# A change to a kernel

A Trainium2 kernel in raw Bass. Each change is traced through the code before it is run; then its result is given, and at the end why.

## The inputs

From the reference program:

~~~python
kernel_name = 'mk_cond_resid_d4_seqx_r8_c07b4d'
~~~

The reference program's inputs, by name, type and shape:

~~~text
x: float32 [32, 32, 256]
itok_B_1_198: int32 [32]
itok_B_0_6: int32 [32]
itok_Bx257_0_4111: int32 [32, 257]
itok_B_37_3939: int32 [32]
itok_B_0_15: int32 [32]
L0_cond_weights: float32 [200, 32, 32]
L1_cond_W: float32 [256, 256]
L1_cond_A: float32 [8, 16, 256]
L1_cond_Bm: float32 [8, 256, 16]
L1_cond_scalings: float32 [8]
L2_cond_Wq: float32 [256, 256]
L2_cond_Wk: float32 [128, 256]
L2_cond_Wv: float32 [128, 256]
L2_cond_Wo: float32 [256, 256]
L2_cond_q_norm_scale: float32 [32]
L2_cond_k_norm_scale: float32 [32]
L2_cond_k_blocks: float32 [4112, 4, 16, 32]
L2_cond_v_blocks: float32 [4112, 4, 16, 32]
L3_cond_W: float32 [16, 256, 256]
L3_cond_b: float32 [16, 256]
~~~

## The kernel

This version passes the check below. Parts that the changes do not touch are left out, as marked.

~~~python
from contextlib import ExitStack
import numpy as np
import concourse.bass as bass
from concourse import mybir
from concourse.alu_op_type import AluOpType as ALU
ACT = mybir.ActivationFunctionType
AX = mybir.AxisListType
F32 = mybir.dt.float32
BF16 = mybir.dt.bfloat16
I32 = mybir.dt.int32
P = 128
B, T, D = 32, 32, 256
KC = D // P
B4 = P // T
NT = B // B4
H, G, HD = 8, 4, 32
GS = H // G
KV = G * HD
BLOCK, WINDOW, NBLK = 16, 128, 257
SLOTS = 257
NPOOL = 16 * NBLK
SCALE = float(D) ** -0.5
EPS = 1e-6
THETA = 10000.0
ADAPTERS, RANK = 8, 16
EXPERTS = 16
NCOND = 200
KEYS = 160
KB = KEYS - P
WB = 11
WROWS = WB * BLOCK
NU = 3
FLAT = B * WB
NW = 3
NWI = B * NW
NEW0 = 0
WIN0 = NEW0 + B * T
NROWS = WIN0 + NU * P * BLOCK
BIG = 1e30
TURN, PV = 6, 7
KEEP_O, PROJECT, KEEP_X3, LAYER3, RESULT = (PV + i for i in (1, 1, 2, 2, 3))
TAIL = RESULT + 1
AHEAD = 10
FIRST = 8
X2_STEP = (1, 3, 6)
TWO_PI_HI = 6.28125
TWO_PI_MID = 0.0019350051879882812
TWO_PI_LO = 2 * np.pi - TWO_PI_HI - TWO_PI_MID
ROUND = 12582912.0
PI_SAFE = 3.1415925
EARLY = ("unit_seq", "unit_blk", "unit_row", "wr_seq", "wr_blk", "wr_row", "in_tile", "quad", "inv")
LATE = ("ident",)
class Columns:
    def __init__(self):
        p = np.arange(P)
        r = lambda a: np.broadcast_to(np.asarray(a, np.float32), (P, len(a)))
        c = lambda a: np.asarray(a, np.float32).reshape(P, -1)
        half = HD // 2
        inv = (np.float32(1.0) / np.power(np.float32(THETA), np.arange(half, dtype=np.float32) / np.float32(half)))
        parts = {
# ... lines 61 to 88 left out
def program(nc, x, cond, adapter_idx, table, kv_lens, expert_ids, W0, W1, A1, B1, s1, Wq, Wk, Wv, Wo, q_norm, k_norm,
# ... lines 90 to 92 left out
    def sb(name, shape, dt=F32):
        return ctx.enter_context(nc.sbuf_tensor(name, shape, dt))
    def sem(name):
        return ctx.enter_context(nc.semaphore(name))
    with ctx:
        kv_rows = nc.dram_tensor("kv_rows", [NROWS, 2 * KV], F32).ap()
        cst = sb("cst", [P, cols.width])
        def C(name, parts=P, a=0, b=None):
            lo, hi = cols.at[name]
            return cst[0:parts, lo + a:(hi if b is None else lo + b)]
# ... lines 103 to 111 left out
        BKV, BQ = natA, sb("BQ", [P, D])
        AT = sb("AT", [P, KC, P])
        BT = sb("BT", [P, D])
# ... lines 115 to 169 left out
        kvA_own = sb("kvA", [P, B // 2, 2 * KV])
        over_blkp = blkp[:, :, :].rearrange("p i c -> p (i c)").rearrange("p (b c) -> p b c", c=2 * KV)
        kvA = lambda b, c: kvA_own[:, b, c] if b < B // 2 else over_blkp[:, b - B // 2, c]
        kvB_own = sb("kvB", [P, NT // 2, 2 * KV])
        VBD = xin[:, 0:4, :].rearrange("p n c -> p (n c)").rearrange("p (g b c) -> p g b c", g=2, b=B4)
        kvB = lambda g, c: kvB_own[:, g, c] if g < NT // 2 else xin[:, g, c]
        KT = sb("KT", [P, 2, B4, KEYS])
        QT = sb("QT", [P, NT, B4, GS * T])
        S = sb("S", [P, 2, 2, KEYS])
        pr = sb("pr", [P, 2, 2, B4, KEYS])
        prB = sb("prB", [P, 2, 2, B4, KB])
# ... lines 181 to 183 left out
        PTA = sb("PTA", [P, 3, 2, P])
        wo_s = PTA[:, 0:2, :, :].rearrange("p c u r -> p c (u r)")
        PTB = sb("PTB", [P, 2, 2, P])
        oT = sb("oT", [P, 2, B4, GS, T])
        x3T = sb("x3T", [P, 2, KC, P])
        NE = 8
        We_own = sb("We", [P, NE // 2, KC, D])
        over_kvn = kvn[:, :, :].rearrange("p n c -> p (n c)").rearrange("p (e c o) -> p e c o", e=NE // 2, c=KC)
        We = lambda b: (We_own if b % NE < NE // 2 else over_kvn)[:, b % (NE // 2), :, :]
        be = sb("be", [P, 2, D])
        res = nat[:, :, 0, :]
        over_kvA = kvA_own[:, :, :].rearrange("p b c -> p (b c)").rearrange("p (i c) -> p i c", i=2)
        flat = lambda t: t.rearrange("p i c -> p (i c)")
        blk_src = [blk[:, 0, :], blk[:, 1, :], blk[:, 2, :], over_kvA[:, 1, :],
                   flat(QT[:, :, :, :].rearrange("p n b c -> p n (b c)")), flat(We_own[:, :, :, :].rearrange("p e c o -> p e (c o)"))]
        window = [flat(blkp[:, :, :]), flat(blk[:, 0:2, :]), flat(blkp[:, :, :])]
        bank = [ctx.enter_context(nc.psum_tensor(f"bank{i}", [P, 512], F32)) for i in range(8)]
# ... lines 201 to 225 left out
        s_ss, s_rt2, s_nstep, s_kready, s_qready = (
            sem(n) for n in ("sums_ready", "roots_ready", "norm_step", "k_ready", "q_ready"))
        s_hi, s_dist, s_mask = sem("middles_ready"), sem("distances_ready"), sem("masks_ready")
        dist = lambda g: pr[:, g, 0, :, :] if g < 2 else \
            nat[:, g % 2, 1:4, :].rearrange("p m d -> p (m d)")[:, 0:B4 * KEYS].rearrange("p (b r) -> p b r", r=KEYS)
        s_kvA = [sem(f"kvA_loaded{i}") for i in range(B)]
        s_kvB = [sem(f"kvB_loaded{i}") for i in range(NT)]
        s_kt, s_kta, s_ktb = sem("k_turned"), sem("kA_kept"), sem("kB_kept")
        s_qtr, s_qt = sem("q_turned"), sem("qT_kept")
        s_vbd = sem("v_diagonal_ready")
        s_sc, s_mx, s_exp, s_ri, s_pn = (sem(n) for n in (
            "scores_ready", "max_ready", "exp_ready", "inverse_ready", "probs_ready"))
        s_pt, s_pts, s_pv, s_ot = sem("probs_turned"), sem("probs_kept"), sem("pv_done"), sem("o_kept")
        s_wo, s_x3, s_l3, s_res = sem("wo_done"), sem("x3_kept"), sem("layer3_done"), sem("result_ready")
        s_we = [sem(f"expert_loaded{i}") for i in range(NE)]
        s_be = [sem(f"expert_bias_loaded{i}") for i in range(2)]
        s_out = [sem(f"output_written{i}") for i in range(2)]
        turned_mix = xaT[0:T, :].rearrange("c (d n q) -> c n q d", n=NT, q=B4)
        mix_part = lambda h, q: (mix[T * q:T * q + T, 4 * h:4 * h + 4, T * q:T * q + T], turned_mix[:, 4 * h:4 * h + 4, q, :])
        k_heads = lambda h: kvn[:, 4 * h:4 * h + 4, 0:KV].rearrange("p n (h e) -> p n h e", e=HD)
        q_heads = lambda h: qn[:, 4 * h:4 * h + 4, :].rearrange("p n (h e) -> p n h e", e=HD)
        of_half = lambda t, h: t[:, 4 * h:4 * h + 4, :].rearrange("p n (h e) -> p n h e", e=HD)
        k_sq, k_sin = (lambda h: of_half(ksq, h)), (lambda h: of_half(ksn, h))
        q_sq = lambda h: of_half(xin, h)
        q_cos, q_sin = (lambda h: qcs[:, :, :].rearrange("p n (h e) -> p n h e", e=HD)), \
            (lambda h: qsn[:, :, :].rearrange("p n (h e) -> p n h e", e=HD))
        table_of = lambda j, k, h, nh: rot[:, j, k, 4 * h:4 * h + 4, :].unsqueeze(2).broadcast_to([P, 4, nh, HD])
        turned = lambda m: m // B4 * (B4 + 1) + m % B4 + 2
        block = ctx.enter_context(nc.Block())
        pool_k = k_blocks.rearrange("n g o d -> n (g o d)")
        pool_v = v_blocks.rearrange("n g o d -> n (g o d)")
        LOADS = [(u, kv) for u in range(NU) for kv in range(2)]
        UNIT_OF = [(b * WB + WB - 1) // P for b in range(B)]
        Q_BANK, Q_STEP = (5, 6, 1, 1), (10, 14)
        def permutation(i):
            u, kv = LOADS[i]
            src = blk_src[i].rearrange("p (g o d) -> p g o d", g=G, o=BLOCK)
            return src, window[u].rearrange("p (o k g d) -> p k g o d", o=BLOCK, k=2, g=G)[:, kv, :, :, :]
        out_rows = out.rearrange("b t d -> (b t) d").rearrange("(n p) d -> n p d", p=P)
        @block.sync
        def _(sp):
            sp.dma_start(cond_i[:, :], cond.unsqueeze(1)).then_inc(s_cond, 16)
            sp.dma_start(lens_i[:, 0:B], kv_lens.partition_broadcast(P)).then_inc(s_lens, 16)
            sp.dma_start(cst[:, 0:cols.early], consts[:, 0:cols.early]).then_inc(s_cst0, 16)
            sp.dma_start(nat[:, :, 0, :], W1.rearrange("(c p) d -> p c d", p=P)).then_inc(s_w1, 16)
            for j in range(2):
                sp.dma_start(xin[:, 4 * j:4 * j + 4, :],
                             x.rearrange("b c t -> (b c) t").rearrange("(n p) t -> p n t", p=P)[:, 4 * j:4 * j + 4, :]) \
                    .then_inc(s_x, 16)
            sp.dma_start(nat[:, 0, 2, :], Wk).then_inc(s_kvw, 16)
            sp.dma_start(nat[:, 1, 2, :], Wv).then_inc(s_kvw, 16)
            sp.dma_start(nat[:, :, 1, :], Wq.rearrange("(c p) d -> p c d", p=P)).then_inc(s_qw, 16)
            def write_window(u, parts):
                for kv in range(2):
                    sp.wait_ge(s_perm[2 * u + kv], 1)
                r0 = WIN0 + u * P * BLOCK
                dst = kv_rows[r0:r0 + P * BLOCK, :].rearrange("(p o) c -> p (o c)", o=BLOCK)
                w = BLOCK * 2 * KV // parts
                for q in range(parts):
                    sp.dma_start(dst[:, q * w:(q + 1) * w], window[u][:, q * w:(q + 1) * w]).then_inc(s_winw[u], 16)
            write_window(0, 1)
            write_window(1, 1)
            for h in range(2):
                sp.wait_ge(s_kready, h + 1)
                r0 = NEW0 + 4 * h * P
                sp.dma_start(kv_rows[r0:r0 + 4 * P, :].rearrange("(j p) c -> p j c", p=P),
                             kvn[:, 4 * h:4 * h + 4, :]).then_inc(s_neww, 16)
            for b in range(FIRST):
                sp.wait_ge(s_kvA[b], 16)
            write_window(2, 4)
            sp.wait_ge(s_ids, 16)
            def expert(b):
                g = b // B4
                if b >= NE:
                    sp.wait_ge(s_l3, (b - NE) // B4 + 1)
                if g >= 2 and b % B4 == 0:
                    sp.wait_ge(s_res, g - 1)
                if b == NE // 2:
                    sp.wait_ge(s_neww, 32)
                e = sp.value_load(ids_i[0:1, b:b + 1], min_val=0, max_val=EXPERTS - 1)
                sp.dma_start(We(b), W3[bass.ds(e, 1), :, :].rearrange("e (c p) o -> p (e c) o", p=P)) \
                    .then_inc(s_we[b % NE], 16)
                sp.dma_start(be[T * (b % B4):T * (b % B4) + T, g % 2, :],
                             b3[bass.ds(e, 1), :].rearrange("e o -> (e o)").partition_broadcast(T)).then_inc(s_be[g % 2], 16)
            for b in range(NE):
                expert(b)
            nxt = NE
            for g in range(NT):
                while nxt < B and (nxt - NE) // B4 <= g and not (nxt % B4 == 0 and nxt // B4 - 1 > g):
                    expert(nxt)
                    nxt += 1
                sp.wait_ge(s_res, g + 1)
                sp.dma_start(out_rows[g], res[:, g % 2, :]).then_inc(s_out[g % 2], 16)
            assert nxt == B
            for j in range(2):
                sp.wait_ge(s_out[j], 16 * NT // 2)
        @block.gpsimd
        def _(pool):
# ... lines 324 to 331 left out
            def link(ins):
                steps[0] += 1
                ins.then_inc(s_astep, 1)
                pool.wait_ge(s_astep, steps[0])
# ... lines 336 to 344 left out
            ptt(ang[:, :, 0, :], pos[:, :].unsqueeze(2).broadcast_to([P, NT, HD // 2]),
                C("inv").unsqueeze(1).broadcast_to([P, NT, HD // 2]), ALU.mult).then_inc(s_an, 1)
            pool.wait_ge(s_tidx, 1)
            table_1 = table.rearrange("b s -> (b s)").unsqueeze(1)
            for u in range(4):
                n = P if u < NU else NWI
                pool.indirect_dma_start(out=tab_i[0:n, u:u + 1], out_offset=None, in_=table_1,
                                        in_offset=bass.IndirectOffsetOnAxis(ap=tidx_i[0:n, u:u + 1], axis=0)).then_inc(s_tab[u], 16)
            def load_blocks(i):
                u, kv = LOADS[i]
                pool.wait_ge(s_tab[u], 16)
                pool.indirect_dma_start(out=blk_src[i], out_offset=None, in_=(pool_k, pool_v)[kv],
                                        in_offset=bass.IndirectOffsetOnAxis(ap=tab_i[:, u:u + 1], axis=0)).then_inc(s_bl[i], 16)
# ... lines 358 to 365 left out
            for oc in range(KC):
                pool.tensor_copy(wo_s[:, oc, :].rearrange("p (s g d) -> p g s d", s=GS, g=G),
                                 nat[:, oc, 3, :].rearrange("p (g s d) -> p g s d", g=G, s=GS)).then_inc(s_wop, 1)
            landed = [0]
            written = lambda b: kv_rows[0:WIN0 + (UNIT_OF[b] + 1) * P * BLOCK, :]
            def windows(b):
                while landed[0] <= UNIT_OF[b]:
                    pool.wait_ge(s_winw[landed[0]], (16, 16, 64)[landed[0]])
                    landed[0] += 1
            def gather_b(g):
                if g == NT // 2:
                    pool.wait_ge(s_ss, 4)
                windows(B4 * g + B4 - 1)
                pool.indirect_dma_start(out=kvB(g, slice(0, 2 * KV)), out_offset=None, in_=written(B4 * g + B4 - 1),
                                        in_offset=bass.IndirectOffsetOnAxis(ap=rowB[:, g:g + 1], axis=0)) \
                    .then_inc(s_kvB[g], 16)
            def gather_a(b):
                if b % B4 == 0:
                    gather_b(b // B4)
                if b == B // 4:
                    pool.wait_ge(s_perm[3], 1)
                if b == B // 2:
                    pool.wait_ge(s_winw[2], 64)
                windows(b)
                pool.indirect_dma_start(out=kvA(b, slice(0, 2 * KV)), out_offset=None, in_=written(b),
                                        in_offset=bass.IndirectOffsetOnAxis(ap=rowA[:, b:b + 1], axis=0)).then_inc(s_kvA[b], 16)
            pool.wait_ge(s_rowi, 5)
            pool.wait_ge(s_neww, 32)
            for b in range(FIRST):
                gather_a(b)
            nxt = FIRST
            for n in range(B + 2):
                if n % B4 == 3 and n // B4 < NT:
                    g = n // B4
                    pool.wait_ge(s_kvB[g], 16)
                    if g == 0:
                        pool.wait_ge(s_ss, 4)
                    if g >= 2:
                        pool.wait_ge(s_pv, B4 * (g - 1))
                    pool.tensor_tensor(VBD[:, g % 2, :, :],
                                       kvB(g, slice(KV, 2 * KV)).unsqueeze(1).broadcast_to([P, B4, KV]),
                                       C("quad").unsqueeze(2).broadcast_to([P, B4, KV]), ALU.mult).then_inc(s_vbd, 1)
                if n >= 2:
                    k = n - 2
                    pool.wait_ge(s_ri, k + 1)
                    pool.tensor_tensor(prB[:, k // B4 % 2, :, k % B4, :], pr[:, k // B4 % 2, :, k % B4, P:KEYS],
                                       ri[:, k % 8, :].unsqueeze(2).broadcast_to([P, 2, KB]), ALU.mult).then_inc(s_pb, 1)
                while nxt < min(B, n + AHEAD):
                    gather_a(nxt)
                    nxt += 1
        @block.scalar
        def _(act):
            act.dma_start(cst[:, cols.early:], consts[:, cols.early:]).then_inc(s_cst, 16)
            act.dma_start(natA[:, :], A1.rearrange("n r d -> (n r) d")).then_inc(s_ab, 16)
            for oc in range(KC):
                act.dma_start(natB[:, oc, :].rearrange("p (n r) -> p n r", r=RANK),
                              B1[:, oc * P:(oc + 1) * P, :].rearrange("n o r -> o n r")).then_inc(s_ab, 16)
            act.dma_start(adp_i[:, :], adapter_idx.partition_broadcast(P)).then_inc(s_adp, 16)
# ... lines 424 to 429 left out
            act.activation(warm[:, 0:1], eps[:, 0:1], ACT.Sin)
            def keep(nth, dst, src):
                act.wait_ge(s_wt, nth)
                act.copy(dst, src).then_inc(s_wtA, 1)
            square = lambda j: bank[j][:, :].rearrange("p (c o) -> p c o", c=2)
            def distance(g, j):
                act.activation(dist(g)[:, j, :], C("iota", P, 0, KEYS), ACT.Square, bias=hi[:, B4 * g + j:B4 * g + j + 1]) \
                    .then_inc(s_dist, 1)
            def distances(g):
                act.wait_ge(s_hi, 1)
                for j in range(B4):
                    distance(g, j)
            def keep_x1(h):
                for c in range(KC):
                    act.wait_ge(s_l0, 2 * h + c + 1)
                    act.copy(x1T[:, c, 512 * h:512 * h + 512], bank[((5, 6), (4, 0))[h][c]][:, :]).then_inc(s_x1A, 1)
            act.wait_ge(s_mixz, 1)
            act.wait_ge(s_mixt, 1)
            for h in range(2):
                for q in (1, 3):
                    dst, src = mix_part(h, q)
                    act.copy(dst, src).then_inc(s_mixA, 1)
            keep(1, AT[:, :, :], bank[3][:, 0:D].rearrange("p (c o) -> p c o", c=KC))
            keep(2, WkvT[:, :, :], square(0))
            act.wait_ge(s_wt, 3)
            for kc in range(KC):
                act.copy(WqT[:, kc, :, :].rearrange("p s (g d) -> p s g d", g=G),
                         bank[2][:, kc * D:(kc + 1) * D].rearrange("p (g s d) -> p s g d", g=G, s=GS)).then_inc(s_wtA, 1)
            for u in range(4):
                n = P if u < NU else NWI
                act.wait_ge(s_tab[u], 16)
                act.copy(tab[0:n, u:u + 1], tab_i[0:n, u:u + 1]).then_inc(s_tabf, 1)
            for u in range(4):
                n = P if u < NU else NWI
                act.wait_ge(s_tabf, u + 1)
                act.activation(diag[0:n, u, 0:n], C("ident", n, 0, n), ACT.Copy, scale=tab[0:n, u:u + 1]).then_inc(s_diag, 1)
# ... lines 466 to 469 left out
            def permute(i):
                src, dst = permutation(i)
                act.wait_ge(s_bl[i], 16)
                if i == 2:
                    for j in range(2):
                        act.wait_ge(s_perm[j], 1)
                if i == 4:
                    act.wait_ge(s_winw[0], 16)
                act.copy(dst, src).then_inc(s_perm[i], 1)
            permute(0)
            permute(1)
# ... lines 481 to 483 left out
            def keep_kv(t):
                act.wait_ge(s_kvp, t + 1)
                b_ = bank[1 + t][:, :].rearrange("p (j c) -> p j c", j=2)
                act.copy(kvn[:, 2 * t:2 * t + 2, :], b_).then_inc(s_kvk, 1)
                act.activation(ksq[:, 2 * t:2 * t + 2, :], b_[:, :, 0:KV], ACT.Square).then_inc(s_kvk, 1)
            def root_k(h):
                act.wait_ge(s_ss, h + 1)
                act.activation(rstdk[:, 4 * h:4 * h + 4, :], ssk[:, 4 * h:4 * h + 4, :], ACT.Sqrt,
                               bias=eps[:, 0:1], scale=1.0 / HD).then_inc(s_rt2, 1)
            def keep_qn(t):
                act.wait_ge(s_qp, t + 1)
                if t == 0:
                    act.wait_ge(s_perm[2], 1)
                b_ = bank[(5, 6, 0, 7)[t]][:, :].rearrange("p (j c) -> p j c", j=2)
                act.copy(qn[:, 2 * t:2 * t + 2, :], b_).then_inc(s_qk, 1)
                act.activation(xin[:, 2 * t:2 * t + 2, :], b_, ACT.Square).then_inc(s_qk, 1)
            def root_q(h):
                act.wait_ge(s_ss, h + 3)
                act.activation(rstd[:, 4 * h:4 * h + 4, :], ssq[:, 4 * h:4 * h + 4, :], ACT.Sqrt,
                               bias=eps[:, 0:1], scale=1.0 / HD).then_inc(s_rt2, 1)
            def keep_x2(k):
                act.wait_ge(s_l1, k + 1)
                act.copy(x2T[:, k % 2, 512 * (k // 2):512 * (k // 2) + 512], bank[(0, 7)[k % 2]][:, :]).then_inc(s_x2, 1)
# ... lines 507 to 530 left out
            act.activation(warm[:, 1:2], eps[:, 0:1], ACT.Exp)
            def keep_q(i):
                act.wait_ge(s_qtr, i + 1)
                if i == 0:
                    act.wait_ge(s_perm[4], 1)
                for j in range(2):
                    act.copy(QT[:, 2 * i + j, :, :].rearrange("p b (s t) -> p s b t", s=GS),
                             bank[Q_BANK[i]][:, j * D:j * D + D].rearrange("p (s b t) -> p s b t", s=GS, b=B4)).then_inc(s_qt, 1)
            def keep_ka(g):
                act.wait_ge(s_kt, 2 * g + 1)
                if g >= 2:
                    act.wait_ge(s_sc, 2 * B4 * (g - 1))
                act.copy(KT[:, g % 2, :, 0:P], bank[1][:, :].rearrange("p (b r) -> p b r", b=B4)).then_inc(s_kta, 1)
            def keep_kb(g):
                act.wait_ge(s_kt, 2 * g + 2)
                if g >= 2:
                    act.wait_ge(s_sc, 2 * B4 * (g - 1))
                act.copy(KT[:, g % 2, :, P:KEYS], bank[1][:, 0:P].rearrange("p (b r) -> p b r", b=B4)).then_inc(s_ktb, 1)
            def keep_probs(seq):
                g, j = divmod(seq, B4 + 1)
                act.wait_ge(s_pt, seq + 1)
                if j == 0:
                    if g >= 2:
                        act.wait_ge(s_pv, B4 * (g - 1))
                    dst = PTB[:, g % 2, :, :]
                else:
                    m = B4 * g + j - 1
                    if m >= 3:
                        act.wait_ge(s_pv, m - 2)
                    dst = PTA[:, m % 3, :, :]
                act.copy(dst, bank[5 + seq % 2][:, 0:2 * P].rearrange("p (u r) -> p u r", u=2)).then_inc(s_pts, 1)
            keep_q(0)
            keep_q(1)
            keep_x2(0)
            keep_ka(0)
            keep_kb(0)
            for n in range(B + TURN):
                if n < B:
                    act.wait_ge(s_mx, 2 * n + 2)
                    if n >= 2 * B4:
                        m = n - 2 * B4
                        act.wait_ge(s_pt, turned(m))
                        act.wait_ge(s_pb, m + 1)
                    for u in range(2):
                        act.activation(pr[:, n // B4 % 2, u, n % B4, :], S[:, n % 2, u, :], ACT.Exp,
                                       bias=nb[:, n % 4, u:u + 1], scale=-1.0,
                                       accum_out=rs[:, n % 8, u:u + 1]).then_inc(s_exp, 1)
                if n in X2_STEP:
                    keep_x2(1 + X2_STEP.index(n))
                if n % B4 == 1 and n // B4 + 1 < NT:
                    keep_ka(n // B4 + 1)
                if n % B4 == 2 and n // B4 + 1 < NT:
                    keep_kb(n // B4 + 1)
                if n in Q_STEP:
                    keep_q(2 + Q_STEP.index(n))
                g = n // B4 + 2
                if g < NT:
                    if g >= 4 and n % B4 == 0:
                        act.wait_ge(s_mask, g - 1)
                    distance(g, n % B4)
                m = n - TURN
                if m >= 0:
                    if m % B4 == 0:
                        keep_probs(turned(m) - 2)
                    keep_probs(turned(m) - 1)
        @block.vector
        def _(dve):
            ix = [0]
            def step(ins):
                ix[0] += 1
                ins.then_inc(s_ix, 1)
                dve.wait_ge(s_ix, ix[0])
            tt, ts, stt, cp = dve.tensor_tensor, dve.tensor_scalar, dve.scalar_tensor_tensor, dve.tensor_copy
            dve.wait_ge(s_lens, 16)
            dve.wait_ge(s_set, 3)
            step(cp(lens[:, :], lens_i[:, :]))
            step(ts(first[:, :], lens[:, :], float(WINDOW - 1), 0.0, ALU.subtract, ALU.max))
            step(cp(first_i[:, :], first[:, :]))
# ... lines 609 to 632 left out
            def masks(g):
                dve.wait_ge(s_dist, B4 * (g + 1))
                ts(mask[:, B4 * g:B4 * g + B4, :], dist(g), (WINDOW / 2) ** 2, -BIG, ALU.is_ge, ALU.mult).then_inc(s_mask, 1)
            nstep = [0]
            def nlink(ins):
                nstep[0] += 1
                ins.then_inc(s_nstep, 1)
                dve.wait_ge(s_nstep, nstep[0])
            def norm_rotate(j, h, nh, heads, sq, cosp, sinp, ss, rr, kept, scaled, sin_done, done):
                def sums():
                    dve.wait_ge(s_kvk if j else s_qk, kept)
                    dve.tensor_reduce(ss[:, 4 * h:4 * h + 4, :], sq, AX.X, ALU.add).then_inc(s_ss, 1)
                def scale():
                    dve.wait_ge(s_rt2, h + 1 if j else h + 3)
                    nlink(dve.reciprocal(rr[:, 4 * h:4 * h + 4, :], rr[:, 4 * h:4 * h + 4, :]))
                    tt(heads, heads, rr[:, 4 * h:4 * h + 4, :].unsqueeze(3).broadcast_to([P, 4, nh, HD]), ALU.mult).then_inc(scaled, 1)
                def cosines():
                    dve.wait_ge(scaled, h + 1)
                    nlink(tt(cosp, heads, table_of(j, 0, h, nh), ALU.mult))
                def sines():
                    tt(sinp, heads, table_of(j, 1, h, nh), ALU.mult).then_inc(sin_done, 1)
                def add_halves():
                    e0, e1 = slice(0, HD // 2), slice(HD // 2, HD)
                    dve.wait_ge(sin_done, h + 1)
                    tt(heads[:, :, :, e0], cosp[:, :, :, e0], sinp[:, :, :, e1], ALU.add).then_inc(s_nstep, 1)
                    tt(heads[:, :, :, e1], cosp[:, :, :, e1], sinp[:, :, :, e0], ALU.add).then_inc(s_nstep, 1)
                    nstep[0] += 2
                    dve.wait_ge(s_nstep, nstep[0])
                    dve.sem_inc(done, 1)
# ... lines 662 to 666 left out
            SUMS, BY_ROOT, COS, SIN, ADD = range(5)
# ... lines 668 to 696 left out
            def scale_down(h):
                dve.wait_ge(s_xa, h + 1)
                tt(xaT[:, 512 * h:512 * h + 512].rearrange("p (b t) -> p b t", t=T),
                   bank[5 + h][:, :].rearrange("p (b t) -> p b t", t=T),
                   amask[:, 16 * h:16 * h + 16].unsqueeze(2).broadcast_to([P, 16, T]), ALU.mult).then_inc(s_xas, 1)
# ... lines 702 to 730 left out
            def rotations(j):
                for k in range(2):
                    for hf in range(2):
                        e = slice(HD // 2 * hf, HD // 2 * hf + HD // 2)
                        tt(rot[:, j, k, :, e], trig[:, :, 1 - k, :],
                           ns[:, j, k, e].unsqueeze(1).broadcast_to([P, NT, HD // 2]), ALU.mult).then_inc(s_rt, 1)
            dve.wait_ge(s_tr, 1)
            rotations(1)
# ... lines 739 to 766 left out
            def normalise(n):
                dve.wait_ge(s_exp, 2 * n + 2)
                dve.reciprocal(ri[:, n % 8, :], rs[:, n % 8, :]).then_inc(s_ri, 1)
                dve.wait_ge(s_ri, n + 1)
                for u in range(2):
                    e_ = pr[:, n // B4 % 2, u, n % B4, 0:P]
                    ts(e_, e_, ri[:, n % 8, u:u + 1], None, ALU.mult).then_inc(s_pn, 1)
            for n in range(B + TAIL):
                if n < B:
                    if n % B4 == 0:
                        dve.wait_ge(s_mask, n // B4 + 1)
                    if n >= 2:
                        dve.wait_ge(s_exp, 2 * n - 2)
                    for u in range(2):
                        dve.wait_ge(s_sc, 2 * n + u + 1)
                        dve.tensor_tensor_reduce(S[:, n % 2, u, :], bank[2 + (2 * n + u) % 3][:, 0:KEYS], mask[:, n, :],
                                                 -SCALE, 3e38, ALU.add, ALU.min, nb[:, n % 4, u:u + 1]).then_inc(s_mx, 1)
                k = n - KEEP_X3
                if 0 <= k < B and k % B4 == B4 - 1:
                    g = k // B4
                    dve.wait_ge(s_wo, g + 1)
                    if g == 0:
                        dve.wait_ge(s_x2, 4)
                    if g >= 2:
                        dve.wait_ge(s_l3, g - 1)
                    tt(x3T[:, g % 2, :, :], bank[7][:, 0:D].rearrange("p (c r) -> p c r", c=KC),
                       x2T[:, :, g * P:(g + 1) * P], ALU.add).then_inc(s_x3, 1)
                k = n - KEEP_O
                if 0 <= k < B and k % B4 == B4 - 1:
                    g = k // B4
                    dve.wait_ge(s_pv, k + 1)
                    if g >= 2:
                        dve.wait_ge(s_wo, g - 1)
                    cp(oT[:, g % 2, :, :, :].rearrange("p b s t -> p b (s t)"),
                       bank[0][:, 0:D].rearrange("p (b c) -> p b c", b=B4)).then_inc(s_ot, 1)
                if 2 <= n < B + 2:
                    normalise(n - 2)
                if 1 <= n <= 4:
                    q_part[1][n]()
                if n % B4 == 1 and n // B4 >= 1 and n // B4 + 1 < NT:
                    masks(n // B4 + 1)
                k = n - RESULT
                if 0 <= k < B and k % B4 == B4 - 1:
                    g = k // B4
                    dve.wait_ge(s_l3, g + 1)
                    dve.wait_ge(s_be[g % 2], 16 * B4 * (g // 2 + 1))
                    if g >= 2:
                        dve.wait_ge(s_out[g % 2], 16 * (g // 2))
                    tt(res[:, g % 2, :], bank[7][:, D:2 * D], be[:, g % 2, :], ALU.add).then_inc(s_res, 1)
        @block.tensor
        def _(pe):
            mm, tr = pe.matmul, pe.transpose
            pe.wait_ge(s_cst, 16)
            def turn_square(j, src, m, waits):
                for s, v in waits:
                    pe.wait_ge(s, v)
                for kc in range(KC):
                    for oc in range(KC):
                        c0 = kc * D + oc * P
                        i_ = tr(bank[j][:, c0:c0 + P], src[:, oc, m, kc * P:(kc + 1) * P], ident)
                i_.then_inc(s_wt, 1)
            def mix_down(h):
                pe.wait_ge(s_mix, 2 * h + 2)
                pe.wait_ge(s_mixA, 2 * h + 2)
                if h == 0:
                    pe.wait_ge(s_x, 32)
                else:
                    pe.wait_ge(s_wtA, 2)
                for c in range(KC):
                    for t in range(4):
                        i_ = mm(bank[(5, 6, 4, 0)[2 * h + c]][:, t * P:(t + 1) * P], xin[:, 4 * h + t, c * P:(c + 1) * P],
                                mix[:, 4 * h + t, :], start=True, stop=True)
                    i_.then_inc(s_l0, 1)
            def down(h):
                pe.wait_ge(s_x1A, 2 * (h + 1))
                pe.wait_ge(s_wtA, 1)
                for kc in range(KC):
                    i_ = mm(bank[5 + h][:, :], AT[:, kc, :], x1T[:, kc, 512 * h:512 * h + 512], start=(kc == 0), stop=(kc == KC - 1))
                i_.then_inc(s_xa, 1)
            def broadcast_blocks():
                pe.wait_ge(s_diag, 4)
                pe.wait_ge(s_set, 3)
                for u in range(4):
                    n = min(P, FLAT - u * P) if u < NU else NWI
                    c0 = u * P if u < NU else FLAT
                    i_ = mm(bank[7][0:NWI, c0:c0 + n], ones[0:n, 0:NWI], diag[0:n, u, 0:n], start=True, stop=True)
                i_.then_inc(s_brd, 1)
            def count_overwrites():
                pe.wait_ge(s_inr, 2)
                mm(bank[7][0:NWI, 448:448 + BLOCK], later[0:NWI, :], wr[0:NWI, 2, :], start=True, stop=True).then_inc(s_cnt, 1)
            def find_new_rows():
                pe.wait_ge(s_val, 1)
                hits = hit[0:NWI, :].rearrange("p (b j) -> p b j", j=WB)
                for j in range(WB):
                    i_ = mm(bank[7][0:B, j * BLOCK:(j + 1) * BLOCK], hits[:, :, j], wr[0:NWI, 3, :], start=True, stop=True)
                i_.then_inc(s_nrow, 1)
            def compose(j, at, src):
                for dc in range(KC):
                    for oc in range(KC):
                        mm(bank[j][:, dc * D:(dc + 1) * D], nat[:, oc, 0, dc * P:(dc + 1) * P], src(oc),
                           start=(oc == 0), stop=(oc == KC - 1))
                for oc in range(KC):
                    i_ = mm(bank[at][:, 0:D], natB[:, oc, :], src(oc), start=(oc == 0), stop=(oc == KC - 1))
                i_.then_inc(s_wt, 1)
            def layer1(k):
                oc, h = k % 2, k // 2
                if k == 0:
                    pe.wait_ge(s_wtA, 10)
                if k < 2:
                    pe.wait_ge(s_qk, NT)
                else:
                    pe.wait_ge(s_x2, k - 1)
                o = bank[(0, 7)[k % 2]]
                for kc in range(KC):
                    mm(o[:, :], W1T[:, kc, oc * P:(oc + 1) * P], x1T[:, kc, 512 * h:512 * h + 512], start=(kc == 0), stop=False)
                mm(o[:, :], BT[:, oc * P:(oc + 1) * P], xaT[:, 512 * h:512 * h + 512], start=False, stop=True).then_inc(s_l1, 1)
            def project_kv(i):
                if i % 2 == 0:
                    pe.wait_ge(s_xas, i // 2 + 1)
                for t in (2 * i, 2 * i + 1):
                    o = bank[1 + i][:, (t % 2) * D:(t % 2) * D + D]
                    for kc in range(KC):
                        mm(o, x1T[:, kc, t * P:(t + 1) * P], WkvT[:, kc, :], start=(kc == 0), stop=False)
                    i_ = mm(o, xaT[:, t * P:(t + 1) * P], BKV[:, :], start=False, stop=True)
                i_.then_inc(s_kvp, 1)
            def project_q(i):
                if i == 0:
                    pe.wait_ge(s_wtA, 8)
                if i == 3:
                    pe.wait_ge(s_rowi, 5)
                for t in (2 * i, 2 * i + 1):
                    o = bank[(5, 6, 0, 7)[i]][:, (t % 2) * D:(t % 2) * D + D]
                    for kc in range(KC):
                        mm(o, x1T[:, kc, t * P:(t + 1) * P], WqT[:, kc, :, :].rearrange("p s c -> p (s c)"), start=(kc == 0), stop=False)
                    i_ = mm(o, xaT[:, t * P:(t + 1) * P], BQ[:, :], start=False, stop=True)
                i_.then_inc(s_qp, 1)
            def turn_rows():
                pe.wait_ge(s_rowf, 1)
                tr(bank[7][:, 200:200 + B], rows[:, 1, 0:P], ident[0:B, 0:B])
                tr(bank[7][0:KB, 240:240 + B], rows[:, 1, P:KEYS], ident[0:B, 0:B]).then_inc(s_rowT, 1)
# ... lines 907 to 938 left out
            pe.wait_ge(s_wop, KC)
            for s in range(GS):
                for oc in range(KC):
                    c0 = s * D + oc * P
                    i_ = tr(bank[3][:, c0:c0 + P],
                            wo_s[:, oc, s * KV:(s + 1) * KV], ident)
            i_.then_inc(s_wt, 1)
            project_q(2)
            project_q(3)
            def turn_q(i):
                pe.wait_ge(s_qready, i // 2 + 1)
                for j in range(2):
                    for c in range(GS):
                        i_ = tr(bank[Q_BANK[i]][:, j * D + c * P:j * D + c * P + P],
                                qn[:, 2 * i + j, c * KV:(c + 1) * KV], ident)
                i_.then_inc(s_qtr, 1)
            def turn_ka(g):
                if g >= 1:
                    pe.wait_ge(s_ktb, g)
                else:
                    pe.wait_ge(s_wtA, 11)
                for i, n in enumerate(Q_STEP):
                    if g == n // B4 + 2:
                        pe.wait_ge(s_qt, 2 * (i + 3))
                for j in range(B4):
                    b = B4 * g + j
                    pe.wait_ge(s_kvA[b], 16)
                    i_ = tr(bank[1][:, j * P:(j + 1) * P], kvA(b, slice(0, KV)), ident)
                i_.then_inc(s_kt, 1)
            def turn_kb(g):
                pe.wait_ge(s_kta, g + 1)
                pe.wait_ge(s_kvB[g], 16)
                tr(bank[1][:, 0:P], kvB(g, slice(0, KV)), ident).then_inc(s_kt, 1)
            def scores(n):
                g, j = divmod(n, B4)
# ... lines 974 to 976 left out
                    pe.wait_ge(s_qt, g + 1)
                for u in range(2):
                    i = 2 * n + u
                    if i >= 3:
                        pe.wait_ge(s_mx, i - 2)
                    for k in range(2):
                        h = slice(HD * (2 * u + k), HD * (2 * u + k) + HD)
                        i_ = mm(bank[2 + i % 3][GS * T * k:GS * T * k + GS * T, 0:KEYS], QT[h, g, j, :], KT[h, g % 2, j, :],
                                start=True, stop=True)
                    i_.then_inc(s_sc, 1)
            def turn_probs(seq):
                g, j = divmod(seq, B4 + 1)
                if j == 0:
                    pe.wait_ge(s_pb, B4 * (g + 1))
                else:
                    pe.wait_ge(s_pn, 2 * (B4 * g + j))
                if seq >= 2:
                    pe.wait_ge(s_pts, seq - 1)
                else:
                    pe.wait_ge(s_qt, 4)
                for u in range(2):
                    src = prB[:, g % 2, u, :, :].rearrange("p b r -> p (b r)") if j == 0 else pr[:, g % 2, u, j - 1, 0:P]
                    i_ = tr(bank[5 + seq % 2][:, u * P:(u + 1) * P], src, ident)
                i_.then_inc(s_pt, 1)
            def pv(n):
                g, j = divmod(n, B4)
                pe.wait_ge(s_pts, g * (B4 + 1) + j + 2)
                if j == 0:
                    if g:
                        pe.wait_ge(s_ot, g)
                    else:
                        pe.wait_ge(s_x2, 3)
                pe.wait_ge(s_vbd, g + 1)
                for k in range(G):
                    o = bank[0][HD * k:HD * k + HD, j * GS * T:(j + 1) * GS * T]
                    c = slice(GS * T * (k % 2), GS * T * (k % 2) + GS * T)
                    v = slice(KV + HD * k, KV + HD * k + HD)
                    mm(o, kvA(n, v), PTA[:, n % 3, k // 2, c], start=True, stop=False)
                    i_ = mm(o, VBD[:, g % 2, j, HD * k:HD * k + HD], PTB[:, g % 2, k // 2, c], start=False, stop=True)
                i_.then_inc(s_pv, 1)
            def project(g):
                pe.wait_ge(s_ot, g + 1)
                if g:
                    pe.wait_ge(s_res, g)
                else:
                    pe.wait_ge(s_x2, 4)
                for oc in range(KC):
                    for s in range(GS):
                        i_ = mm(bank[7][:, oc * P:(oc + 1) * P], WoT[:, s, oc * P:(oc + 1) * P], oT[:, g % 2, :, s, :],
                                start=(s == 0), stop=(s == GS - 1))
                i_.then_inc(s_wo, 1)
            def layer3(g):
                pe.wait_ge(s_x3, g + 1)
                o = bank[7][:, D:2 * D]
                for kc in range(KC):
                    mm(o[:, kc * P:(kc + 1) * P], x3T[:, g % 2, kc, :], ident, start=(kc == 0), stop=False, skip_group_check=True)
                for j in range(B4):
                    b = B4 * g + j
                    pe.wait_ge(s_we[b % NE], 16 * (b // NE + 1))
                    for kc in range(KC):
                        i_ = mm(o[T * j:T * j + T, :], x3T[:, g % 2, kc, T * j:T * j + T], We(b)[:, kc, :],
                                start=False, stop=(kc == KC - 1), skip_group_check=True)
                i_.then_inc(s_l3, 1)
            turn_q(0)
# ... lines 1041 to 1045 left out
            for n in range(B + TAIL):
                if n + 1 < B:
                    scores(n + 1)
                if n in X2_STEP:
                    layer1(1 + X2_STEP.index(n))
                if n % B4 == 1 and n // B4 + 1 < NT:
                    turn_ka(n // B4 + 1)
                if n % B4 == 2 and n // B4 + 1 < NT:
                    turn_kb(n // B4 + 1)
                if n in Q_STEP:
                    pe.wait_ge(s_ktb, n // B4 + 2)
                    turn_q(2 + Q_STEP.index(n))
                m = n - TURN
                if 0 <= m < B:
                    if m % B4 == 0:
                        turn_probs(turned(m) - 2)
                    turn_probs(turned(m) - 1)
                if 0 <= n - PV < B:
                    pv(n - PV)
                k = n - PROJECT
                if 0 <= k < B and k % B4 == B4 - 1:
                    project(k // B4)
                k = n - LAYER3
                if 0 <= k < B and k % B4 == B4 - 1:
                    layer3(k // B4)
_INS = ["x", "itok_B_1_198", "itok_B_0_6", "itok_Bx257_0_4111", "itok_B_37_3939", "itok_B_0_15", "L0_cond_weights",
        "L1_cond_W", "L1_cond_A", "L1_cond_Bm", "L1_cond_scalings", "L2_cond_Wq", "L2_cond_Wk", "L2_cond_Wv",
        "L2_cond_Wo", "L2_cond_q_norm_scale", "L2_cond_k_norm_scale", "L2_cond_k_blocks", "L2_cond_v_blocks",
        "L3_cond_W", "L3_cond_b"]
def kernel(**inputs):
    from concourse import bacc
    from concourse.bass_utils import run_bass_kernel_spmd
    nc = bacc.Bacc("TRN2", target_bir_lowering=False, num_devices=1)
    arrays, args = {}, []
    for name in _INS:
        a = np.ascontiguousarray(inputs[name])
        arrays[f"in_{name}"] = a
        args.append(nc.dram_tensor(f"in_{name}", a.shape, mybir.dt.from_np(a.dtype), kind="ExternalInput").ap())
    c = Columns().data
    arrays["in_consts"] = c
    args.append(nc.dram_tensor("in_consts", c.shape, F32, kind="ExternalInput").ap())
    args.append(nc.dram_tensor("out", (B, T, D), F32, kind="ExternalOutput").ap())
    program(nc, *args)
    r = run_bass_kernel_spmd(nc, [arrays], core_ids=[0])
    return r.results[0]["out"]
~~~

## The check

Each version is built for the chip and then run in the instruction-level simulator with its race detector on. The run must end, and the outputs must be finite and agree with the reference within bounds. A version can fail by a data race, a semaphore race, a deadlock, NaN or inf, wrong values, a read of memory that it has not written, or a refusal by the build. The simulator fills memory that was never written with NaN and refuses most reads of bytes that still belong to an earlier tile. The race detector takes semaphore waits and drains, with what follows from them, as order. Queue order serves between TensorE's matmuls and transposes, except in the row-tile case below; on another engine it does not order a compute instruction's write after an earlier compute instruction's read, whatever the distance. It also counts as data races, when nothing orders them, two engines on one PSUM bank and 32-partition quadrant, reads included; two matmuls from different row tiles of one tiling mode into one bank and quadrant; and two Pool instructions in which different Q7 cores both read or both write the same 16 partitions, the cores being counted from each operand's start partition. A wait on an engine's compute instruction covers its earlier compute instructions. Most reads of SBUF or PSUM bytes last written under another tensor's name are refused, padding included.

## Change 1, to the kernel above

~~~diff
--- before.py
+++ after.py
@@ -37,8 +37,8 @@
 WIN0 = NEW0 + B * T
 NROWS = WIN0 + NU * P * BLOCK
 BIG = 1e30
-TURN, PV = 6, 7
-KEEP_O, PROJECT, KEEP_X3, LAYER3, RESULT = (PV + i for i in (1, 1, 2, 2, 3))
+TURN, PV, TURN_TAIL, PV_TAIL = 3, 4, 6, 7
+KEEP_O, PROJECT, KEEP_X3, LAYER3, RESULT = (8 + i for i in (0, 0, 1, 1, 2))
 TAIL = RESULT + 1
 AHEAD = 10
 FIRST = 8
@@ -235,7 +235,7 @@
         s_vbd = sem("v_diagonal_ready")
         s_sc, s_mx, s_exp, s_ri, s_pn = (sem(n) for n in (
             "scores_ready", "max_ready", "exp_ready", "inverse_ready", "probs_ready"))
-        s_pt, s_pts, s_pv, s_ot = sem("probs_turned"), sem("probs_kept"), sem("pv_done"), sem("o_kept")
+        s_pt, s_pts, s_pv, s_pvt, s_ot = (sem(n) for n in ("probs_turned", "probs_kept", "pv_main_done", "pv_done", "o_kept"))
         s_wo, s_x3, s_l3, s_res = sem("wo_done"), sem("x3_kept"), sem("layer3_done"), sem("result_ready")
         s_we = [sem(f"expert_loaded{i}") for i in range(NE)]
         s_be = [sem(f"expert_bias_loaded{i}") for i in range(2)]
@@ -250,13 +250,14 @@
         q_cos, q_sin = (lambda h: qcs[:, :, :].rearrange("p n (h e) -> p n h e", e=HD)), \
             (lambda h: qsn[:, :, :].rearrange("p n (h e) -> p n h e", e=HD))
         table_of = lambda j, k, h, nh: rot[:, j, k, 4 * h:4 * h + 4, :].unsqueeze(2).broadcast_to([P, 4, nh, HD])
-        turned = lambda m: m // B4 * (B4 + 1) + m % B4 + 2
+        turned = lambda m: m // B4 * (B4 + 1) + m % B4 + 1
+        tail_turned = lambda g: (g + 1) * (B4 + 1)
         block = ctx.enter_context(nc.Block())
         pool_k = k_blocks.rearrange("n g o d -> n (g o d)")
         pool_v = v_blocks.rearrange("n g o d -> n (g o d)")
         LOADS = [(u, kv) for u in range(NU) for kv in range(2)]
         UNIT_OF = [(b * WB + WB - 1) // P for b in range(B)]
-        Q_BANK, Q_STEP = (5, 6, 1, 1), (10, 14)
+        Q_BANK, Q_STEP = (5, 6, 1, 1), (11, 15)
         def permutation(i):
             u, kv = LOADS[i]
             src = blk_src[i].rearrange("p (g o d) -> p g o d", g=G, o=BLOCK)
@@ -401,13 +402,15 @@
                     if g == 0:
                         pool.wait_ge(s_ss, 4)
                     if g >= 2:
-                        pool.wait_ge(s_pv, B4 * (g - 1))
+                        pool.wait_ge(s_pvt, g - 1)
                     pool.tensor_tensor(VBD[:, g % 2, :, :],
                                        kvB(g, slice(KV, 2 * KV)).unsqueeze(1).broadcast_to([P, B4, KV]),
                                        C("quad").unsqueeze(2).broadcast_to([P, B4, KV]), ALU.mult).then_inc(s_vbd, 1)
                 if n >= 2:
                     k = n - 2
                     pool.wait_ge(s_ri, k + 1)
+                    if k % B4 == 0 and k >= 2 * B4:
+                        pool.wait_ge(s_pt, tail_turned(k // B4 - 2))
                     pool.tensor_tensor(prB[:, k // B4 % 2, :, k % B4, :], pr[:, k // B4 % 2, :, k % B4, P:KEYS],
                                        ri[:, k % 8, :].unsqueeze(2).broadcast_to([P, 2, KB]), ALU.mult).then_inc(s_pb, 1)
                 while nxt < min(B, n + AHEAD):
@@ -549,22 +552,19 @@
             def keep_probs(seq):
                 g, j = divmod(seq, B4 + 1)
                 act.wait_ge(s_pt, seq + 1)
-                if j == 0:
+                if j == B4:
                     if g >= 2:
-                        act.wait_ge(s_pv, B4 * (g - 1))
+                        act.wait_ge(s_pvt, g - 1)
                     dst = PTB[:, g % 2, :, :]
                 else:
-                    m = B4 * g + j - 1
+                    m = B4 * g + j
                     if m >= 3:
                         act.wait_ge(s_pv, m - 2)
                     dst = PTA[:, m % 3, :, :]
                 act.copy(dst, bank[5 + seq % 2][:, 0:2 * P].rearrange("p (u r) -> p u r", u=2)).then_inc(s_pts, 1)
-            keep_q(0)
-            keep_q(1)
-            keep_x2(0)
             keep_ka(0)
             keep_kb(0)
-            for n in range(B + TURN):
+            for n in range(B + TURN_TAIL):
                 if n < B:
                     act.wait_ge(s_mx, 2 * n + 2)
                     if n >= 2 * B4:
@@ -589,10 +589,11 @@
                         act.wait_ge(s_mask, g - 1)
                     distance(g, n % B4)
                 m = n - TURN
-                if m >= 0:
-                    if m % B4 == 0:
-                        keep_probs(turned(m) - 2)
+                if 0 <= m < B:
                     keep_probs(turned(m) - 1)
+                g = n - TURN_TAIL
+                if g >= 0 and g % B4 == 0:
+                    keep_probs(tail_turned(g // B4) - 1)
         @block.vector
         def _(dve):
             ix = [0]
@@ -782,7 +783,7 @@
                         dve.tensor_tensor_reduce(S[:, n % 2, u, :], bank[2 + (2 * n + u) % 3][:, 0:KEYS], mask[:, n, :],
                                                  -SCALE, 3e38, ALU.add, ALU.min, nb[:, n % 4, u:u + 1]).then_inc(s_mx, 1)
                 k = n - KEEP_X3
-                if 0 <= k < B and k % B4 == B4 - 1:
+                if 0 <= k < B and k % B4 == 0:
                     g = k // B4
                     dve.wait_ge(s_wo, g + 1)
                     if g == 0:
@@ -792,9 +793,9 @@
                     tt(x3T[:, g % 2, :, :], bank[7][:, 0:D].rearrange("p (c r) -> p c r", c=KC),
                        x2T[:, :, g * P:(g + 1) * P], ALU.add).then_inc(s_x3, 1)
                 k = n - KEEP_O
-                if 0 <= k < B and k % B4 == B4 - 1:
+                if 0 <= k < B and k % B4 == 0:
                     g = k // B4
-                    dve.wait_ge(s_pv, k + 1)
+                    dve.wait_ge(s_pvt, g + 1)
                     if g >= 2:
                         dve.wait_ge(s_wo, g - 1)
                     cp(oT[:, g % 2, :, :, :].rearrange("p b s t -> p b (s t)"),
@@ -806,7 +807,7 @@
                 if n % B4 == 1 and n // B4 >= 1 and n // B4 + 1 < NT:
                     masks(n // B4 + 1)
                 k = n - RESULT
-                if 0 <= k < B and k % B4 == B4 - 1:
+                if 0 <= k < B and k % B4 == 0:
                     g = k // B4
                     dve.wait_ge(s_l3, g + 1)
                     dve.wait_ge(s_be[g % 2], 16 * B4 * (g // 2 + 1))
@@ -986,34 +987,42 @@
                     i_.then_inc(s_sc, 1)
             def turn_probs(seq):
                 g, j = divmod(seq, B4 + 1)
-                if j == 0:
+                if j == B4:
                     pe.wait_ge(s_pb, B4 * (g + 1))
                 else:
-                    pe.wait_ge(s_pn, 2 * (B4 * g + j))
+                    pe.wait_ge(s_pn, 2 * (B4 * g + j + 1))
                 if seq >= 2:
                     pe.wait_ge(s_pts, seq - 1)
                 else:
                     pe.wait_ge(s_qt, 4)
                 for u in range(2):
-                    src = prB[:, g % 2, u, :, :].rearrange("p b r -> p (b r)") if j == 0 else pr[:, g % 2, u, j - 1, 0:P]
+                    src = prB[:, g % 2, u, :, :].rearrange("p b r -> p (b r)") if j == B4 else pr[:, g % 2, u, j, 0:P]
                     i_ = tr(bank[5 + seq % 2][:, u * P:(u + 1) * P], src, ident)
                 i_.then_inc(s_pt, 1)
+            def o_part(j, k):
+                return bank[0][HD * k:HD * k + HD, j * GS * T:(j + 1) * GS * T]
             def pv(n):
                 g, j = divmod(n, B4)
-                pe.wait_ge(s_pts, g * (B4 + 1) + j + 2)
+                pe.wait_ge(s_pts, turned(n))
                 if j == 0:
                     if g:
                         pe.wait_ge(s_ot, g)
                     else:
                         pe.wait_ge(s_x2, 3)
+                for k in range(G):
+                    c = slice(GS * T * (k % 2), GS * T * (k % 2) + GS * T)
+                    i_ = mm(o_part(j, k), kvA(n, slice(KV + HD * k, KV + HD * k + HD)), PTA[:, n % 3, k // 2, c],
+                            start=(j == 0), stop=False, skip_group_check=True)
+                i_.then_inc(s_pv, 1)
+            def pv_tails(g):
+                pe.wait_ge(s_pts, tail_turned(g))
                 pe.wait_ge(s_vbd, g + 1)
-                for k in range(G):
-                    o = bank[0][HD * k:HD * k + HD, j * GS * T:(j + 1) * GS * T]
-                    c = slice(GS * T * (k % 2), GS * T * (k % 2) + GS * T)
-                    v = slice(KV + HD * k, KV + HD * k + HD)
-                    mm(o, kvA(n, v), PTA[:, n % 3, k // 2, c], start=True, stop=False)
-                    i_ = mm(o, VBD[:, g % 2, j, HD * k:HD * k + HD], PTB[:, g % 2, k // 2, c], start=False, stop=True)
-                i_.then_inc(s_pv, 1)
+                for j in range(B4):
+                    for k in range(G):
+                        c = slice(GS * T * (k % 2), GS * T * (k % 2) + GS * T)
+                        i_ = mm(o_part(j, k), VBD[:, g % 2, j, HD * k:HD * k + HD], PTB[:, g % 2, k // 2, c],
+                                start=False, stop=(j == B4 - 1), skip_group_check=True)
+                i_.then_inc(s_pvt, 1)
             def project(g):
                 pe.wait_ge(s_ot, g + 1)
                 if g:
@@ -1055,19 +1064,18 @@
                 if n in Q_STEP:
                     pe.wait_ge(s_ktb, n // B4 + 2)
                     turn_q(2 + Q_STEP.index(n))
-                m = n - TURN
-                if 0 <= m < B:
-                    if m % B4 == 0:
-                        turn_probs(turned(m) - 2)
-                    turn_probs(turned(m) - 1)
+                if 0 <= n - TURN < B:
+                    turn_probs(turned(n - TURN) - 1)
+                if 0 <= n - TURN_TAIL < B and (n - TURN_TAIL) % B4 == 0:
+                    turn_probs(tail_turned((n - TURN_TAIL) // B4) - 1)
                 if 0 <= n - PV < B:
                     pv(n - PV)
-                k = n - PROJECT
-                if 0 <= k < B and k % B4 == B4 - 1:
-                    project(k // B4)
-                k = n - LAYER3
-                if 0 <= k < B and k % B4 == B4 - 1:
-                    layer3(k // B4)
+                if 0 <= n - PV_TAIL < B and (n - PV_TAIL) % B4 == 0:
+                    pv_tails((n - PV_TAIL) // B4)
+                if 0 <= n - PROJECT < B and (n - PROJECT) % B4 == 0:
+                    project((n - PROJECT) // B4)
+                if 0 <= n - LAYER3 < B and (n - LAYER3) % B4 == 0:
+                    layer3((n - LAYER3) // B4)
 _INS = ["x", "itok_B_1_198", "itok_B_0_6", "itok_Bx257_0_4111", "itok_B_37_3939", "itok_B_0_15", "L0_cond_weights",
         "L1_cond_W", "L1_cond_A", "L1_cond_Bm", "L1_cond_scalings", "L2_cond_Wq", "L2_cond_Wk", "L2_cond_Wv",
         "L2_cond_Wo", "L2_cond_q_norm_scale", "L2_cond_k_norm_scale", "L2_cond_k_blocks", "L2_cond_v_blocks",
~~~

### Trace

1. Diff, in order.
- Constants: `TURN, PV` become 3, 4. `TURN_TAIL, PV_TAIL` = 6, 7 are new. `KEEP_O, PROJECT, KEEP_X3, LAYER3, RESULT` = 8, 8, 9, 9, 10.
- `s_pvt` is added, with the names reassigned.
- `turned(m)` is lowered by one, `tail_turned(g)` = 5(g+1) is new, and `Q_STEP` = (11, 15).
- Pool: the VBD reuse wait goes to `s_pvt`, and the prB reuse wait on `s_pt` is new.
- ScalarE `keep_probs`: the tail is now j == 4. The calls `keep_q(0)`, `keep_q(1)`, `keep_x2(0)` are removed. The loop runs to `B + TURN_TAIL`, with main and tail copies split.
- VectorE: keeps fire at `k % B4 == 0`, and KEEP_O waits on `s_pvt`.
- TensorE: `turn_probs` has the new order. `pv` is split into `pv` and `pv_tails` with `start=(j == 0)` on bank 0. The loop calls are rearranged.

2. New counts, group 0. The main transposes are seq 0..3 and the tail is seq 4. `turned(n)` gives 1, 2, 3, 4 for n = 0..3, then 6 for n = 4. `tail_turned(0)` = 5. TensorE issues seq 0..3 at n = 3..6, and seq 4 also at n = 6 after seq 3. ScalarE keeps them in that order. `pv(0)` waits `s_pts` >= 1 and `pv_tails(0)` waits 5. The last main is m = 31: seq = 7·5+3 = 38. The last tail is seq 39, at n = 34, inside B + 6 = 38. The counting is consistent.

3. Does `start=(j == 0)` spoil bank 0? Per the Trainium skill's PSUM page, a first matmul clears the has_written bits of the whole bank in the quadrants it writes, and a later matmul without it overwrites where bits are clear. For j = 0, each k clears its own quadrant 32k and fills columns 0..63. For j = 1..3 the columns 64j..64j+63 have clear bits, so they overwrite. The tails then add in all four column ranges. No further start falls between them, because `pv(4)` at n = 8 follows `pv_tails(0)` at n = 7. The sums are right.

4. Buffers under the new order.
- PTA slot m % 3 is refilled after `s_pv` >= m - 2, and `s_pv` still counts one per sequence.
- PTB and VBD wait `s_pvt` >= g - 1, which covers `pv_tails(g-2)`, their last reader.
- prB of group 2 waits `s_pt` >= `tail_turned(0)` = 5, the transpose that reads it.
- `pr` of n = 8 waits `s_pt` >= 1, the transpose of sequence 0, plus `s_pb` >= 1.
- `kvA` readers stay on TensorE, and the gathers write one destination per b.

These close.

5. Bank 0 and oT. KEEP_O(0) at VectorE n = 8 waits `s_pvt` >= 1, and `pv(4)` waits `s_ot` >= 1 before writing bank 0. `project(0)` at n = 8 waits `s_ot` >= 1. KEEP_X3 at n = 9 waits `s_wo` >= 1. No cycle is visible there: VectorE's n = 8 score steps come before KEEP_O, and TensorE issued `scores(8)` at n = 7, before `pv(4)`.

6. The removed block. `keep_q(0)` and `keep_q(1)` held the waits `s_qtr` >= 1, 2 and `s_perm[4]` >= 1, and each gave `s_qt` two increments while writing QT groups 0..3. `keep_x2(0)` waited `s_l1` >= 1 and gave `s_x2` one. Is there another call? `keep_q` is defined directly above these lines, after the hidden stretch 507 to 530, so that stretch cannot call it. The printed ScalarE loop calls only `keep_q(2 + Q_STEP.index(n))`. The hunk offsets (+3 before this hunk, 0 after it) agree with the printed additions and removals, so no unseen insertion moved the calls.

7. Who needs `s_qt`? `scores` has `pe.wait_ge(s_qt, g + 1)` for group 0, value 1; its guard is among the lines left out (974 to 976). `turn_probs` is fully printed: seq < 2 takes `pe.wait_ge(s_qt, 4)`. TensorE reaches `turn_probs(0)` at n = 3. The remaining increments come from `keep_q(2)` at ScalarE n = 11 (giving 2) and `keep_q(3)` at n = 15 (giving 4).

8. Can ScalarE reach n = 11 while TensorE stands at n = 3? By then TensorE has issued `scores` up to 4. ScalarE at n = 5 waits `s_mx` >= 12, which VectorE gives only after `s_sc` >= 12, that is after `scores(5)`, issued at TensorE n = 4. Earlier still, ScalarE n = 3 goes to `keep_probs(0)`, which waits `s_pt` >= 1 from that same blocked `turn_probs(0)`. So TensorE waits for `s_qt` = 4, ScalarE waits for `s_pt` = 1, and neither moves. Independently, `keep_q(2)` needs `s_qtr` >= 3 from `turn_q(2)`, at TensorE n = 11. The cycle is certain on every schedule.

9. If the guard in `scores` lets its wait run for group 0, the stop comes earlier: TensorE waits `s_qt` >= 1 and ScalarE n = 0 waits `s_mx` >= 2, which needs scores. The kind of failure is the same.

10. Second count: `s_x2`. Printed increments are now only `keep_x2(1)`, `(2)`, `(3)`, which total 3. `project(0)` and KEEP_X3 for g = 0 wait `s_x2` >= 4, which these calls never reach. Also `pv(0)` at n = 4 waits 3, and the third would come at ScalarE n = 6, needing `scores(6)` from TensorE n = 5. That is another cycle behind the first.

11. Could NaN or unwritten QT be seen first? QT groups 0..3 have no writer of queries now, and `scores` reads `QT[h, g, j, :]`. That read sits after `pe.wait_ge(s_qt, g + 1)`, which holds it if its unseen guard covers group 0, as an indented wait with value g + 1 suggests. With that wait active, nothing unwritten is read before the stop.

12. Weighing: the new order of transposes, the split accumulation and the reuse waits hold up. The three dropped ScalarE calls leave `s_qt` and `s_x2` short. The first thing met should be TensorE waiting on `s_qt` for ever, with ScalarE and VectorE behind it. A read of QT groups 0..3 without their queries is only possible if the hidden guard skips group 0. The forecast is a deadlock.

Verdict before the run: it deadlocks (chance of passing: 2 in 100).

### Result

The version deadlocked.

~~~text
DeadlockException: Deadlock detected!
simulate(): machine quiescent with 64 timeline(s) still parked — deadlock:
  core 0 I-1166: parked on SemWait { wait: SyncWait { sync_type: semaphore, id: 231, ant_name: Some("max_ready"), wait_mode: sem_ge_imm, wait_value: Some(2), wait_reg: None }, receive_overhead_ns: 8 }
  core 0 I-1718: parked on SemWait { wait: SyncWait { sync_type: semaphore, id: 230, ant_name: Some("scores_ready"), wait_mode: sem_ge_imm, wait_value: Some(1), wait_reg: None }, receive_overhead_ns: 7 }
[cut]
~~~

## Trying a fix

Steps 6, 9 and 10 found it. VectorE's wait `scores_ready` >= 1 and ScalarE's `max_ready` >= 2 fit step 9's stop before the first scores; the cut message does not print TensorE's wait. A repair must supply four `s_qt` increments, the QT groups 0..3 and the fourth `s_x2` increment.

~~~diff
--- before.py
+++ after.py
@@ -563,4 +563,7 @@
                     dst = PTA[:, m % 3, :, :]
                 act.copy(dst, bank[5 + seq % 2][:, 0:2 * P].rearrange("p (u r) -> p u r", u=2)).then_inc(s_pts, 1)
+            keep_q(0)
+            keep_q(1)
+            keep_x2(0)
             keep_ka(0)
             keep_kb(0)
~~~

`s_qt` reaches 4 before `turn_probs(0)`, and 6 and 8 for `turn_ka(4)` and `turn_ka(5)`. `s_x2` reaches 3 at ScalarE n = 3 for `pv(0)` and 4 at n = 6 for `project(0)`. The calls stand where the passing kernel had them. The remaining risk is that the first deadlock hid a fault in the split accumulation, whose first three column ranges get no `stop=True`; the counts themselves close, so a pass is likely. Chance of passing: 90 in 100.

The patched version passed the check.

The passing run confirms that the three calls cure the deadlock and that the check finds no fault behind it, the missing `stop=True` on three column ranges included; the patched version was not run on a chip. The patch adds back only calls, with their waits and copies, that the kernel had before the change, and gives up no part of the new order. Reading the stop as step 9's rests on the left-out guard in `scores`.

## Why change 1 failed

The rule comes from the code: a `wait_ge` is met only by increments that some engine issues. Before the change, `keep_q(0)`, `keep_q(1)` and `keep_x2(0)` stood ahead of the ScalarE loop, so their increments depended on nothing inside it; the `keep_q` calls that remained lie behind the scores that need them. A chip would hang too: the Trainium skill's page on debugging hangs names unsatisfiable semaphore waits as a cause.

The trace in hindsight. The forecast was right. Step 6 decided it by finding the dropped calls, and step 9 described the stop that fits the message.

Step 8 is false about this run where it says "ScalarE waits for `s_pt` = 1": ScalarE stopped at n = 0, so `keep_probs(0)` was never reached. The cycle that the step calls "certain on every schedule" did not form, because an earlier one stopped the run.

Steps 7, 9 and 11 rested on the left-out guard in `scores`. The result shows that no score finished, which fits an active wait for group 0. Step 10's second shortage is real in the code but was not reached. The patched version does not have it, since `keep_x2(0)` brings the total to four. Its pass also supports steps 2 to 5.

To carry over. When a reordering removes calls ahead of a pipelined loop, list each call's waits, increments and written buffer, and recount every semaphore at each of its waits, with only the increments that can come without that wait being met first.
